# A change to a kernel

A Trainium2 kernel in raw Bass. Each change is traced through the code before it is run; then its result is given, and at the end why.

## The inputs

From the reference program:

~~~python
kernel_name = 'mk_gnn_resnorm_d4_gnn_r32_20a787'
~~~

The reference program's inputs, by name, type and shape:

~~~text
x: float32 [6250, 64]
src: int32 [100000]
dst: int32 [100000]
edge_attr_32: float32 [100000, 32]
edge_type_2: int32 [100000]
L0_gnn_relation_emb: float32 [2, 64]
L0_gnn_att_w: float32 [128, 1]
L0_gnn_att_b: float32 [1]
L0_gnn_W_w: float32 [64, 64]
L0_gnn_W_b: float32 [64]
L1_gnn_W_std: float32 [64, 64]
L1_gnn_a_src_std: float32 [64]
L1_gnn_a_dst_std: float32 [64]
L1_gnn_b_std: float32 [64]
L1_gnn_W_skip: float32 [128, 64]
L1_gnn_a_src_skip: float32 [64]
L1_gnn_a_dst_skip: float32 [64]
L1_gnn_b_skip: float32 [64]
L2_gnn_Wq: float32 [64, 64]
L2_gnn_bq: float32 [64]
L2_gnn_Wk: float32 [64, 64]
L2_gnn_bk: float32 [64]
L2_gnn_Wf: float32 [64, 64]
L2_gnn_bf: float32 [64]
L3_gnn_Wq: float32 [3, 64, 64]
L3_gnn_Wk: float32 [3, 64, 64]
L3_gnn_Wv: float32 [3, 64, 64]
L3_gnn_Wo: float32 [3, 64, 64]
L3_gnn_We: float32 [3, 32, 4]
L3_gnn_Wem: float32 [3, 160, 32]
L3_gnn_bem: float32 [3, 32]
L3_gnn_gn: float32 [3, 64]
L3_gnn_bn: float32 [3, 64]
L3_gnn_ge: float32 [3, 32]
L3_gnn_be: float32 [3, 32]
~~~

## The kernel

This version passes the check below. Parts that the changes do not touch are left out, as marked.

~~~python
from contextlib import ExitStack, contextmanager
import math
import numpy as np
import concourse.bass as bass
from concourse import mybir
F32 = mybir.dt.float32
I32 = mybir.dt.int32
BF16 = mybir.dt.bfloat16
F32R = mybir.dt.float32r
ALU = mybir.AluOpType
ACT = mybir.ActivationFunctionType
AX = mybir.AxisListType
P = 128
N, E, D, DE, NH = 6250, 100000, 64, 32, 4
C = -(-N // P)
NP = P * C
K = 28
CHUNKS = 28
KT = K * CHUNKS
# ... lines 20 to 22 left out
REP = 4
# ... lines 24 to 27 left out
class Link:
    def __init__(self, eng, sem, base=0):
        self.eng, self.sem, self.base, self.n = eng, sem, base, 0
    def __call__(self, ins):
        self.n += 1
        ins.then_inc(self.sem, 1)
        self.eng.wait_ge(self.sem, self.base + self.n)
# ... lines 35 to 110 left out
def flat(ap):
    return ap.rearrange("p a b -> p (a b)")
# ... lines 113 to 118 left out
COLUMN_RING = 2
NG = 7
KEY_W = KT // NG
# ... lines 122 to 132 left out
    return (work, later), (halves, dict(pairs=[P, 2, ADDED, P], hot_pe=[P, PE_COLS, P], heads=[P, 2, PE_COLS, D]))
# ... lines 134 to 140 left out
        first, keys = ph.shared("keys", dict(turn=[P, KT], turned=[P, NG, P]), dict(keys=[P, K, P]))
# ... lines 142 to 144 left out
        later.update(sc_neg=ph.sbuf("sc_neg", [P, CHUNKS, PE_COLS])[:], sc_c=ph.sbuf("sc_c", [P, CHUNKS, PE_COLS])[:],
                     sc_s=ph.sbuf("sc_s", [P, CHUNKS, PE_COLS])[:], sc_rel=ph.sbuf("sc_rel", [P, CHUNKS, PE_COLS])[:])
# ... lines 147 to 149 left out
        g.before, g.after = ph.sbuf("before", [P, P]), ph.sbuf("after", [P, P])
# ... lines 151 to 153 left out
def prepare(nc, g, a, ph, banks, tiles, halves, later):
# ... lines 155 to 159 left out
    b_rows, turn, turned, sc_neg, sc_c, sc_s, sc_rel = (later[n] for n in "b_rows turn turned sc_neg sc_c sc_s sc_rel".split())
# ... lines 161 to 178 left out
    sums = ph.sbuf("sums", [P, 4, C])
# ... lines 180 to 249 left out
        link = Link(v, s["dve_link"])
# ... lines 251 to 310 left out
        for part, ids in enumerate((hi_f, lo_f)):
# ... lines 312 to 361 left out
    def _(pe):
# ... lines 363 to 379 left out
        for i, (r0, r1) in enumerate(KEY_TURNS):
            mm = nc.tensor.transpose(ps_turn[i], flat(set_row[:])[:, r0:r1], g.ident[:])
# ... lines 382 to 384 left out
        for i in range(NG):
            mm = nc.tensor.transpose(ps_edge[:, i * P:(i + 1) * P], turn[:, i * KEY_W:(i + 1) * KEY_W], g.ident[:])
# ... lines 387 to 394 left out
def layer0_edges(nc, g, a, ph, banks, tiles, ready):
# ... lines 396 to 405 left out
    b_rows, pairs, earlier, sums, prod, keys = (tiles[n] for n in "b_rows pairs earlier sums prod keys".split())
    found_d, member_c, member_s, xa, hot_pe, heads = (
        tiles[n] for n in "found_d member_c member_s xa hot_pe heads".split())
# ... lines 409 to 436 left out
    LINKS = 11
# ... lines 438 to 468 left out
    def _(v):
# ... lines 470 to 496 left out
        def spread_column(q0, i):
            slot = i % COLUMN_RING
# ... lines 499 to 503 left out
        def one(chunk, t, b, before):
# ... lines 505 to 525 left out
            first = b_f[:, b, :, 0]
            link(nc.vector.scalar_tensor_tensor(first, g.seed[:, 0:D], g.same[:, bass.ds(chunk * K, 1)], first,
                                                ALU.mult, ALU.add))
            for f0, f1 in SPREAD:
                part = flat(b_f[:, b, f0:f1, :])
# ... lines 531 to 577 left out
    def _(pe):
        pe.wait_ge(s["hot_opened"], 1)
        for acc in ps_acc:
            mm = nc.tensor.matmul(acc, row_hot[:, 0, 0:P], flat(column[:, 0, 0])[:, 0:acc.shape[1]], start=True, stop=False)
        mm.then_inc(s["column_used"], COLUMN_RING)
        def add_column(q0, i, end=False):
            slot = i % COLUMN_RING
            pe.wait_ge(s["column_done"], q0 + i + 1)
            pe.wait_ge(s["row_hot_made"], q0 + i + 1)
            for j, acc in enumerate(ps_acc):
                for part in range(2):
                    mm = nc.tensor.matmul(acc, row_hot[:, slot, j * P:(j + 1) * P],
                                          flat(column[:, slot, part])[:, 0:acc.shape[1]], start=False, stop=end and part == 1)
            mm.then_inc(s["closed" if end else "column_used"], 1)
        def one(chunk, t, b, before):
# ... lines 593 to 599 left out
            for i in range(PE_COLS):
                mm = nc.tensor.matmul(ps_d[:, i, :], hot_pe[:, i, :], dot[:], start=True, stop=True)
# ... lines 602 to 605 left out
            for r, (k0, k1) in enumerate(SG):
                pe.wait_ge(s["bank_taken"], ROUNDS * chunk + r + 1)
                for k in range(k0, k1):
                    mm = nc.tensor.matmul(ps_one[:, (k - k0) * D:(k - k0 + 1) * D],
# ... lines 610 to 616 left out
    def _(act):
# ... lines 618 to 622 left out
        nc.scalar.copy(b_f[:, 0], b_rows[:, 0].rearrange("p k f -> p f k")).then_inc(s["b_turned"], 1)
        act.wait_ge(s["row_hot"], 1)
        act.wait_ge(s["hot_opened"], 1)
        def hot_row(chunk, i):
            slot = i % COLUMN_RING
# ... lines 628 to 635 left out
        def one(chunk, t, b, before):
            def rows(i0, i1):
# ... lines 638 to 644 left out
            for r, (k0, k1) in enumerate(SG):
# ... lines 646 to 650 left out
                nc.scalar.copy(flat(sums[:, b, k0:k1, :]), ps_one[:, 0:(k1 - k0) * D]).then_inc(s["bank_taken"], 1)
# ... lines 652 to 657 left out
            nc.scalar.copy(b_f[:, 1 - b], b_rows[:, 1 - b].rearrange("p k f -> p f k")).then_inc(s["b_turned"], 1)
# ... lines 659 to 668 left out
    def _(gp):
# ... lines 670 to 679 left out
        with gp.Fori(0, LOOPS) as t:
            for b in range(2):
# ... lines 682 to 684 left out
                for k in range(ADDED):
# ... lines 686 to 691 left out
                    gp.indirect_dma_start(g.d_acc[r][:, :], offset(idx[:, b, k:k + 1]), sums[:, b, k, :], None,
# ... lines 693 to 695 left out
                gp.wait_ge(added[b][r], 16 * (PER * LOOPS + 1))
        gp.wait_ge(s["x_spread"], 16 * C)
# ... lines 698 to 704 stand in the diff
KF = 2 * D
KF_RING = 3
HOT_RING = 2
AHEAD = 2
STEPS = AHEAD + CHUNKS
SETS = 7
SET = C // SETS
# ... lines 712 to 715 left out
def edge_tiles(kind, update=False, clear=None, cols=None, **_):
    X = COLS.get(kind, 0)
    multi_kind = kind == "multi"
    H = NH if multi_kind else 1
    R = D + 2 * H
    TW = {"gat": D + 2, "dot": 2 * D, "multi": 2 * D + DE if update else 2 * D}[kind]
    BW = {"gat": 1, "dot": D, "multi": D + DE if update else D}[kind]
    EW = DE if kind == "multi" else 1
    tiles = dict(b_f=[P, 2, BW, K], values=[P, 2, R, K], state=[P, K, R], e_rows=[P, 2, K, EW],
                 e_T=[P, K // 4 if kind == "multi" else 1, P], sq=[P, K, EW],
                 zeros=[P, 96])
    tiles.update(mx=[D + H, P + 1], sm=[D + H, P + 1], fac=[D + H, 2, P])
    if cols and multi_kind:
        del tiles["sq"], tiles["zeros"]
        tiles.update(em_out=[P, K, EW], prod=[P, K, D])
    elif kind == "multi":
        tiles.update(em_rows=[P, 1, K, EW], em_out=[P, K, EW])
    if kind != "dot" and not (cols and multi_kind):
        tiles.update(b_rows=[P, K, BW], prod=[P, K, D if multi_kind else 1])
    if kind == "gat":
        tiles.update(found=[P, X // 2, TW, SET])
    return dict(rows=[P, 2, K, TW]), tiles
class Picks:
    def __init__(self, nc, g, ph, kind, ahead, cols=None):
        X = self.X = cols or COLS[kind]
        self.ahead, self.first = ahead, AHEAD - ahead
        self.wide = kind == "dot"
        self.ring = kind == "multi"
# ... lines 744 to 765 left out
def one_hots(nc, g, act, pk, n, place, first=False):
    if not first:
        act.wait_ge(pk.s["cols_done"], pk.X * (n - 2))
# ... lines 769 to 773 left out
def one_hots_end(nc, act, pk, n, place):
    X = pk.X
    act.wait_ge(pk.s["hot_link"], n)
    for i0, i1 in ((0, X // 2), (X // 2, X)):
        part = pk.hot[:, place, i0:i1].rearrange("p x s e -> p (x s e)")
        last = nc.scalar.activation(part, part, ACT.Relu, bias=1.0, scale=-1.0)
    last.then_inc(pk.s["hot_made"], 1)
def half_hots(nc, g, act, pk, n, m, first=False):
# ... lines 782 to 789 left out
    part = pk.hot[:, m].rearrange("p x s e -> p (x s e)")
    nc.scalar.activation(part, part, ACT.Relu, bias=1.0, scale=-1.0).then_inc(pk.s["hot_made"], 1)
def column_hot(nc, g, act, pk, n, i, slot, first=False):
    q = pk.X * (n - 1) + i
    if not first:
        act.wait_ge(pk.s["cols_done"], 2 * (q - 1))
    act.wait_ge(pk.s["keys_loaded"], 16 * n)
    for j in range(SETS):
        last = nc.scalar.activation(pk.hot[:, slot, j, :].rearrange("p (a e) -> p a e", a=2), pk.keys[:, i], ACT.Abs,
                                    bias=g.row[:, j * SET:j * SET + 1], scale=-1.0)
    last.then_inc(pk.s["hot_link"], 1)
    act.wait_ge(pk.s["hot_link"], q + 1)
    part = pk.hot[:, slot].rearrange("p s e -> p (s e)")
    nc.scalar.activation(part, part, ACT.Relu, bias=1.0, scale=-1.0).then_inc(pk.s["hot_made"], 1)
def split_set(nc, g, v, pk, j, heads, part):
    link = Link(v, pk.s["pair_link"], j)
# ... lines 806 to 813 left out
def edges(nc, g, ph, banks, rows, tiles, ready, kind, pk=None, a=None, update=False, clear=None, ahead=0, cols=None):
    H = NH if kind == "multi" else 1
    FZ = D + H
    R = FZ + H
# ... lines 818 to 822 left out
    BW = spread.shape[1]
    seed0 = D + 1 if kind == "gat" else 0
    states = g.d_e72 if kind == "multi" else g.d_e66
    multi = kind == "multi"
    EW = DE if multi else 1
    G4 = K // 4
    HALVES = ((0, 4), (4, G4))
    wide_rows = kind != "gat"
    MR = SPREAD_ROWS if wide_rows else 1
# ... lines 832 to 834 left out
    ring = multi and pk is not None
# ... lines 836 to 842 left out
    X = pk.X if pk else 0
# ... lines 844 to 851 left out
    rows = rows["rows"]
    b_f, values, state, e_rows, e_T = (tiles[n] for n in "b_f values state e_rows e_T".split())
    sq, zeros = (None, None) if ring else (tiles["sq"], tiles["zeros"])
    dot = kind == "dot"
    if dot:
        b_rows = g.h[:, 0:K, :]
        lent = views(flat(g.proj[:]), dict(prod=[P, K, D], found=[P, KF, SET]))
# ... lines 859 to 879 left out
    if X:
        picks, keys, hot, member = pk.s, pk.keys[:], pk.hot, pk.member
# ... lines 882 to 887 left out
        elif ring:
            ps_half = [banks[:, i, 0:SET * HALF] for i in (3, 7)]
# ... lines 890 to 892 left out
    ps_eT, ps_em, ps_both, ps_same, ps_w, ps_keep = (
# ... lines 894 to 910 left out
    def e_columns(b, q):
        return e_rows[:, b, 4 * q:4 * q + 4, :].rearrange("p k f -> p (k f)")
# ... lines 913 to 921 left out
    def _(sp):
# ... lines 923 to 928 left out
        if ring:
            sp.wait_ge(picks["hot_made"], X)
            sp.dma_start(keys, step_keys(g, X, 2 + AT).rearrange("p (x a e) -> p x a e", a=2, e=P // 2)
                         ).then_inc(picks["keys_loaded"], 16)
        for n in range(2, 2 if not X or ring else 3 if dot else AH + 4):
            sp.wait_ge(picks["hot_made"], HB * (n - 1))
            sp.dma_start(keys, step_keys(g, X, n + AT)).then_inc(picks["keys_loaded"], 16)
# ... lines 936 to 944 left out
        def one(t, b, more):
            chunk = 2 * t + b
            cols = bass.ds(chunk * K, K)
            if multi:
# ... lines 949 to 951 left out
                sp.dma_start(e_rows[:, b], edge_rows(g.d_edge)[:, cols, :]).then_inc(s["e_loaded"][b], 16)
# ... lines 953 to 958 left out
            if X and more:
                sp.sem_inc(s["sp_steps"], 1)
                if ring:
                    sp.wait_ge(picks["hot_made"], X * (chunk + 2))
                    sp.dma_start(keys, step_keys(g, X, chunk + 3 + AT).rearrange("p (x a e) -> p x a e", a=2, e=P // 2)
                                 ).then_inc(picks["keys_loaded"], 16)
                elif dot:
                    sp.wait_ge(picks["hot_made"], 2 * (chunk + 2))
                    sp.dma_start(keys, step_keys(g, X, chunk + 3 + AT)).then_inc(picks["keys_loaded"], 16)
                else:
                    sp.wait_ge(picks["hot_made"], chunk + AH + 3)
                    sp.dma_start(keys, step_keys(g, X, chunk + AH + 4 + AT)).then_inc(picks["keys_loaded"], 16)
# ... lines 971 to 984 left out
    def _(gp):
# ... lines 986 to 1002 left out
        if ring:
            gp.wait_ge(s["b_turned"], CHUNKS + 2)
            gp.wait_ge(picks["cols_taken"], 2 * X * CHUNKS)
            nc.gpsimd.tensor_copy(g.h, g.x).then_inc(s["h_kept"], 1)
# ... lines 1007 to 1016 stand in the diff
            act.wait_ge(s["we_product"], chunk + 1)
            if ring:
                nc.scalar.copy(flat(we_rows[:]), ps_logits).then_inc(s["we_ready"], 1)
                return
            for i, q0, q1 in THIRDS:
                cp = nc.scalar.copy(we_rows[:, 4 * q0:4 * q1, :].rearrange("p (q k) h -> p q (k h)", k=4),
                                    product(i, q0, q1)[:, :, 0:16])
            cp.then_inc(s["we_ready"], 1)
        def save_product(chunk, cols):
# ... lines 1026 to 1031 left out
            cp.then_inc(s["em_copied"], 1)
            act.wait_ge(s["em_copied"], chunk + 2)
            act.dma_start(edge_rows(g.d_em)[:, cols, :], em_out[:]).then_inc(s["em_stored"][0], 16)
        def turn_b(chunk, b):
            act.wait_ge(s["b_loaded"], 16 * (chunk + 1))
            nc.scalar.copy(b_f[:, b], b_rows[:].rearrange("p k f -> p f k")).then_inc(s["b_turned"], 1)
        act.dma_start(prime[0:1, 0:1], g.d_x[0:1, 0:1]).then_inc(s["stored"], 16)
        for n in range(2, AH + 3 if X and kind == "gat" else 2):
            one_hots(nc, g, act, pk, n, n % 2, n == 2)
            one_hots_end(nc, act, pk, n, n % 2)
        for b in range(2):
            if update:
# ... lines 1044 to 1051 stand in the diff
        for b in range(2):
            turn_b(b, b)
# ... lines 1054 to 1067 stand in the diff
                nc.scalar.activation(norm, norm, ACT.Gelu_apprx_tanh).then_inc(s["gelu_done"], 1)
                act.wait_ge(s["centred"], chunk + 1)
# ... lines 1070 to 1072 left out
                turn_e(chunk)
# ... lines 1074 to 1080 left out
            if kind == "gat" and more:
# ... lines 1082 to 1088 left out
                wide = nc.scalar.activation(keep[:, h * FR:(h + 1) * FR, 1:], mid(factors[:, 0, h, 1:], FR), ACT.Exp)
            wide.then_inc(s["factors_wide"], 1)
# ... lines 1091 to 1098 stand in the diff
                act.wait_ge(s["q_done"], chunk + 1)
            else:
                act.wait_ge(s["spread_done"], (PARTS + 1) * (chunk + 1) + 1)
            if update:
# ... lines 1103 to 1106 left out
            nc.scalar.copy(state[:, :, 0:FA], values[:, b, 0:FA, :].rearrange("p f k -> p k f"))
            act.wait_ge(s["states_done"], chunk + 1)
            nc.scalar.copy(state[:, :, FA:], values[:, b, FA:, :].rearrange("p f k -> p k f")).then_inc(s["states_turned"], 1)
            act.wait_ge(s["states_turned"], chunk + 3)
            act.dma_start(edge_rows(states)[:, cols, :], state[:]).then_inc(s["stored"], 16)
# ... lines 1112 to 1119 stand in the diff
        act.wait_ge(s["stored"], 16 * (CHUNKS + 1))
        for b in range(2):
            if update:
# ... lines 1123 to 1126 left out
    def _(pe):
        def columns(n, place, first=False):
            pe.wait_ge(picks["hot_made"], n)
            for i in range(X):
                users = [x for x in range(X) if bank_of[x] == bank_of[i]]
                if i > users[0]:
                    pe.wait_ge(picks["cols_taken"], X * (n - 1) + users[0] + 1)
                elif not first:
                    pe.wait_ge(picks["cols_taken"], X * (n - 2) + users[-1] + 1)
                for j in range(SETS):
                    for part in range(2):
                        mm = nc.tensor.matmul(ps_cols[i], hot[:, place, i, j, :], flat(g.pair[:, part, j]),
                                              start=(j, part) == (0, 0), stop=(j, part) == (SETS - 1, 1))
                mm.then_inc(picks["cols_done"], 1)
        def wide_columns(n, first=False):
            for i in range(X):
                pe.wait_ge(picks["hot_made"], 2 * (n - 1) + i // 2 + 1)
                if not first or i >= 2:
                    pe.wait_ge(picks["cols_taken"], X * (n - 1) + i - 1)
                for h in range(2):
                    for j in range(SETS):
                        for part in range(2):
                            mm = nc.tensor.matmul(ps_cols[i][:, h], hot[:, i // 2, i % 2, j, :],
# ... lines 1150 to 1171 stand in the diff
            with pe.Fori(0, LOOPS - 1) as t:
                for b in range(2):
                    wide_columns(2 * t + b + 2)
            wide_columns(CHUNKS)
            pe.wait_ge(picks["cols_taken"], X * CHUNKS)
        elif X:
            pe.wait_ge(picks["pairs_made"], SETS)
# ... lines 1179 to 1184 left out
        def join_tails():
            pe.wait_ge(s["tails_wide"], 1)
            if multi:
                pe.wait_ge(s["em_copied"], CHUNKS + 1)
            nc.tensor.transpose(ps_t[0:FZ, 0:P], g.tail[:, 0:FZ], g.ident[:])
            nc.tensor.transpose(ps_t[0:FZ, P:2 * P], wide[:], g.ident[:]).then_inc(s["tails_turned"], 1)
            pe.wait_ge(s["tails_joined"], 1)
            nc.tensor.transpose(ps_b[:, 0:FZ], sm[:, 0:P], g.ident[0:FZ, 0:FZ])
            nc.tensor.transpose(ps_b[:, FZ:2 * FZ], mx[:, 0:P], g.ident[0:FZ, 0:FZ]).then_inc(s["tails_given"], 1)
# ... lines 1194 to 1196 left out
        pe.wait_ge(s["loaded"], 16 * (2 if update else 1))
        def turn(n, b):
            for half, (q0, q1) in enumerate(HALVES):
                if half:
                    pe.wait_ge(s["e_copied"], 2 * n + 1)
                for q in range(q0, q1):
                    mm = nc.tensor.transpose(ps_eT[:, (q - q0) * P:(q - q0 + 1) * P],
                                             e_columns(b, q), g.ident[:])
                mm.then_inc(s["e_turned"], 1)
        def sums(chunk, b, round_):
            pe.wait_ge(s["em_copied"], chunk + 1)
            pe.wait_ge(s["em_spread"], chunk + 1)
            for i, (q0, q1) in enumerate(HALVES):
                nc.tensor.matmul(ps_em[:, i, 0:(q1 - q0) * P], g.ident[:],
                                 b_f[:, b, D:D + DE, 4 * q0:4 * q1].rearrange("p f k -> p k f"), start=True, stop=False)
            pe.wait_ge(s["em_loaded"][0], 16 * (chunk + 1))
            for i, (q0, q1) in enumerate(HALVES):
                mm = nc.tensor.matmul(ps_em[:, i, 0:(q1 - q0) * P], g.ident[:], em_rows[:, 0, 4 * q0:4 * q1, :],
                                      start=False, stop=False)
            mm.then_inc(s["norm_filled"], 1)
            pe.wait_ge(s["gathered"][b], 16 * KG * (round_ + 1))
            for i, (q0, q1) in enumerate(HALVES):
# ... lines 1219 to 1241 stand in the diff
            return
        with pe.Fori(0, LOOPS) as t:
            for b in range(2):
                chunk = 2 * t + b
                if update:
                    sums(chunk, b, t)
                    pe.wait_ge(s["e_ready"][b], t + 1)
                else:
                    pe.wait_ge(s["e_loaded"][b], 16 * (t + 1))
                turn(chunk, b)
                pe.wait_ge(s["em_copied"], chunk + 1)
                for i, q0, q1 in THIRDS:
                    for q in range(q0, q1):
                        if q % 4 == 0:
                            pe.wait_ge(s["e_copied"], 2 * chunk + q // 4 + 1)
                        mm = nc.tensor.matmul(ps_both[:, i, (q - q0) * (16 + P):(q - q0 + 1) * (16 + P)], e_T[:, q, :], w_cat[:],
                                              start=True, stop=True)
                mm.then_inc(s["we_product"], 1)
        join_tails()
    LINKS = {"gat": 6, "dot": 12, "multi": 17 if update else 11}[kind] + (1 + X if dot else 1 + 2 * X if ring else 3 if X else 0)
    @block.vector
    def _(v):
        def wide_take(n, buf, i, link):
# ... lines 1265 to 1267 left out
            v.wait_ge(picks["cols_done"], X * (n - 1) + i + 1)
            nc.vector.tensor_tensor(found.rearrange("p (h w) c -> p h w c", h=2),
                                    ps_cols[i].rearrange("p h (w c) -> p h w c", c=SET),
                                    member[:, i].unsqueeze(1).unsqueeze(1).to_broadcast([P, 2, HALF, SET]),
                                    ALU.mult).then_inc(picks["cols_taken"], 1)
            v.wait_ge(picks["cols_taken"], X * (n - 1) + i + 1)
            link(nc.vector.tensor_reduce(rows[:, buf, KG + i, :], found, AX.X, ALU.add))
        def ring_take(n, buf, i, link):
            q = X * (n - 1) + i
            if i == 0:
                link(nc.vector.tensor_tensor(member, mid(g.iota[:, 0:SET], X),
                                             bc(g.in_set[:, n + AT - 1, PICKED - X:], SET), ALU.is_equal))
            for h in range(2):
                v.wait_ge(picks["cols_done"], 2 * q + h + 1)
                nc.vector.tensor_tensor(found, ps_half[h].rearrange("p (w c) -> p w c", c=SET),
                                        mid(member[:, i], HALF), ALU.mult).then_inc(picks["cols_taken"], 1)
                v.wait_ge(picks["cols_taken"], 2 * q + h + 1)
                link(nc.vector.tensor_reduce(rows[:, buf, KG + i, h * HALF:(h + 1) * HALF], found, AX.X, ALU.add))
        def take(n, buf, at, i0, i1, link):
# ... lines 1287 to 1289 left out
            for i in range(i0, i1):
                v.wait_ge(picks["cols_done"], X * (n - 1) + i + 1)
                nc.vector.tensor_tensor(found[:, i - i0], ps_cols[i].rearrange("p (w c) -> p w c", c=SET),
                                        mid(member[:, i], TW), ALU.mult).then_inc(picks["cols_taken"], 1)
            v.wait_ge(picks["cols_taken"], X * (n - 1) + i1)
            link(nc.vector.tensor_reduce(rows[:, buf, at + i0:at + i1, :], found[:, 0:i1 - i0], AX.X, ALU.add))
# ... lines 1296 to 1299 left out
        if dot:
            link = Link(v, s["first_link"])
            for i in range(X):
# ... lines 1303 to 1310 stand in the diff
        if clear is not None:
            nc.vector.memset(zeros[:], 0.0).then_inc(s["zeros_set"], 1)
# ... lines 1313 to 1322 left out
        v.sem_inc(s["em_copied"], 1)
# ... lines 1324 to 1326 left out
        def spread_value(chunk, b, start, before):
            v.wait_ge(s["b_turned"], chunk + 1)
            first = b_f[:, b, :, 0]
# ... lines 1330 to 1332 left out
            part = flat(b_f[:, b])
            nc.vector.tensor_tensor_scan(part, g.same[:, bass.ds(start, K)], part, 0.0,
                                         ALU.mult, ALU.add).then_inc(s["spread_done"], 1)
        def first_q(chunk, b):
            v.wait_ge(s["b_turned"], chunk + 1)
            v.wait_ge(s["carried"], chunk + 1)
            first = b_f[:, b, 0:D, 0]
# ... lines 1340 to 1354 left out
        def first_em(chunk, b, before):
            v.wait_ge(s["b_turned"], chunk + 1)
            first = b_f[:, b, D:, 0]
            nc.vector.scalar_tensor_tensor(first, before, g.same[:, bass.ds(chunk * K, 1)], first,
                                           ALU.mult, ALU.add).then_inc(s["em_first"], 1)
        def spread_em(chunk, b):
            v.wait_ge(s["em_first"], chunk + 1)
            v.wait_ge(s["mask_ready"], chunk + 1)
            for f0 in range(D, BW, MR):
                part = flat(b_f[:, b, f0:f0 + MR, :])
# ... lines 1365 to 1379 left out
        if update:
            first_em(0, 0, g.seed[:, D:BW])
            spread_em(0, 0)
        if kind == "gat":
# ... lines 1384 to 1390 stand in the diff
                first_q(chunk, b)
                link(spread_q(b, 0))
                if update:
# ... lines 1394 to 1399 left out
            if update:
# ... lines 1401 to 1404 left out
                v.wait_ge(s["e_loaded"][b], 16 * (t + 1))
# ... lines 1406 to 1456 left out
            v.wait_ge(s["logits_done"], chunk + 1)
            v.wait_ge(s["states_turned"], chunk + 1)
# ... lines 1459 to 1465 stand in the diff
            nc.vector.tensor_copy(V[:, D:FZ, :], weights)
            nc.vector.tensor_tensor(V[:, 0:D, :].rearrange("p (h d) k -> p h d k", h=H),
                                    G[:, :, v0:v0 + D].rearrange("p k (h d) -> p h d k", h=H),
                                    weights.unsqueeze(2).to_broadcast([P, H, HF, K]),
# ... lines 1470 to 1477 stand in the diff
            nc.vector.tensor_tensor(given[:, 0:D].rearrange("p (h d) -> p h d", h=H),
                                    before[:, 0:D].rearrange("p (h d) -> p h d", h=H),
                                    bc(first_f[:], HF), ALU.mult)
# ... lines 1481 to 1486 stand in the diff
                                             ALU.mult, ALU.add)
            for f0, f1, m in SCANS:
                last = nc.vector.tensor_tensor_scan(flat(V[:, f0:f1, :]), flat(keep[:, m:m + f1 - f0, :]),
                                                    flat(V[:, f0:f1, :]), 0.0, ALU.mult, ALU.add)
# ... lines 1491 to 1493 left out
            v.wait_ge(s["states_done"], chunk + 1)
# ... lines 1495 to 1503 stand in the diff
        pairs(v, one)
# ... lines 1505 to 1508 left out
        link = Link(v, s["join_link"])
# ... lines 1510 to 1521 left out
PART_BUFS = 2
TURNS = ((0, 4), (4, GC))
assert C == NG * GC and GC <= 8
def node_tiles(kind, width=D, extra=False, w_o=None, out_w=0, out=None, lent=False, **_):
    R = D + 2 * (NH if kind == "multi" else 1)
    summing = kind == "sum"
    tiles = dict(agg=[P, C, D], part=[P, PART_BUFS if summing else 1, 2, REP, GC * D if summing else 1],
# ... lines 1529 to 1537 stand in the diff
def nodes(nc, g, ph, banks, turned, tiles, kind, rows=None, bias=None, gelu=False, renew=False, w_o=None, h_norm=None, copy=None,
          store=None,
          width=D, weights=None, from_sbuf=False, extra=False, out_w=0, out=None, tables=(),
          spread=None, seed=None, pk=None, lent=False):
    H = NH if kind == "multi" else 1
    FZ = D + H
    R = FZ + H
    states = g.d_e72 if kind == "multi" else g.d_e66
    gat, multi, summing = kind == "gat", kind == "multi", kind == "sum"
    norm = renew or not gat
# ... lines 1548 to 1550 left out
    PARTS, BUFS = 2 * REP, PART_BUFS
# ... lines 1552 to 1559 left out
    place = {o: i for i, o in enumerate(order)}
    per = 512 // out_w if out_w else GC
    pieces = [(k, min(k + per, GC)) for k in range(0, GC, per)]
    NB = len(pieces)
    kin = width + (1 if extra else 0)
    groups = GROUPS
    loads = [x for x in (w_o, h_norm, bias, None if from_sbuf else weights) if x is not None]
    s = ph.signals("dve_link scanned tails_exp boundary written loaded ones_set shifted "
                   "exp_done summed gelu_done mixed activated var_ready rooted normed turned turn_copied stored "
                   "multiplied result_copied tabled spread_done seeded kf0 kf1 kf2 "
# ... lines 1570 to 1576 stand in the diff
    fac2 = ph.sbuf("fac2", [P, 2, FZ])
    both = ph.sbuf("both", [P, FZ])
# ... lines 1579 to 1583 left out
    ls = ph.sbuf("ls", [P, 3, GC])
    share = ph.sbuf("share", [P, 2, GC])
# ... lines 1586 to 1591 left out
    ps_turn, ps_mix, ps_out = (banks[:, 1], banks[:, 2]), banks[:, 3], banks[:, 4:4 + NB]
    fresh = rows[:, :, width - D:width] if gat and not renew else agg
    block = ph.now
    def tables_stored(eng):
# ... lines 1596 to 1598 left out
        eng.wait_ge(s["tabled"], 16 * (len(tables) - (1 if lent else 0)) * NG)
    @block.sync
    def _(sp):
# ... lines 1602 to 1607 left out
        def load_sums(j):
            for ty in range(2):
                for r in range(REP):
                    sums = table_rows(g.d_acc[r][ty * NP:(ty + 1) * NP, :])[:, slice(*groups[j]), :]
                    sp.dma_start(part[:, j % BUFS, ty, r, :].rearrange("p (c f) -> p c f", f=D),
                                 sums).then_inc(s[f"collected{j}"], 16)
# ... lines 1614 to 1632 left out
        if summing:
            for j in range(BUFS, NG):
                sp.wait_ge(s["summed"], j - BUFS + 1)
# ... lines 1636 to 1648 left out
    def _(v):
        link = Link(v, s["dve_link"])
# ... lines 1651 to 1668 left out
        def finish(j):
            cols = slice(*groups[j])
            v.wait_ge(s[f"collected{j}"], 16 * (PARTS if summing else GC))
            if summing:
                sums = part[:, j % BUFS]
                link(nc.vector.tensor_tensor(sums[:, :, 0:2], sums[:, :, 0:2], sums[:, :, 2:4], ALU.add))
                link(nc.vector.tensor_tensor(sums[:, :, 0], sums[:, :, 0], sums[:, :, 1], ALU.add))
                for ty in range(2):
                    by_node = sums[:, ty, 0].rearrange("p (c f) -> p c f", f=D)
                    last = nc.vector.tensor_tensor(by_node, by_node, bc(g.attention[:, ty, cols], D), ALU.mult)
# ... lines 1679 to 1686 stand in the diff
                    v.wait_ge(s["summed"], j)
                link(nc.vector.tensor_scalar(rec[:], st[:, cols, D:D + H], 1e-9, None, ALU.add))
                link(nc.vector.reciprocal(rec[:], rec[:]))
                for h in range(H):
                    w = D // H
                    last = nc.vector.tensor_tensor(agg[:, cols, h * w:(h + 1) * w],
                                                   st[:, cols, h * w:(h + 1) * w], bc(rec[:, :, h], w), ALU.mult)
                last.then_inc(s["summed"], 1)
# ... lines 1695 to 1709 left out
            nc.vector.tensor_tensor(fresh[:, cols, :], own[:], mid(bias_sb[:], GC), ALU.add).then_inc(s["summed"], 1)
        def normalise(j, n=0):
# ... lines 1712 to 1716 left out
            elif summing:
                v.wait_ge(s["activated"], j + 1)
# ... lines 1719 to 1722 left out
            else:
                v.wait_ge(s["summed"], j + 1)
# ... lines 1725 to 1742 left out
        def split(j):
            v.wait_ge(s["result_copied"], NB * (j + 1))
            part = kf[:, j % KF_RING] if lent else g.proj[:, slice(*groups[j]), :]
# ... lines 1746 to 1764 left out
    def _(act):
        if not summing:
            act.wait_ge(s["scanned"], 1)
            nc.scalar.activation(flat(fac2[:]), flat(fac2[:]), ACT.Exp).then_inc(s["tails_exp"], 1)
# ... lines 1769 to 1781 left out
        def functions(j):
            cols = slice(*groups[j])
            if gat:
                act.wait_ge(s["shifted"], j + 1)
                nc.scalar.activation(flat(share[:]), flat(share[:]), ACT.Exp).then_inc(s["exp_done"], 1)
            if gelu:
                act.wait_ge(s["summed"], j + 1)
# ... lines 1789 to 1792 left out
        def copy_turned(step, j):
# ... lines 1794 to 1796 left out
            for i, (k0, k1) in enumerate(TURNS):
                act.wait_ge(s["turned"], 2 * place[step, j] + i + 1)
                nc.scalar.copy(flat(turned_T[0:w, j % 2, k0:k1, :]),
                               ps_turn[i][0:w, 0:(k1 - k0) * P]).then_inc(s["turn_copied"], 1)
# ... lines 1801 to 1808 stand in the diff
        if mix:
            copy_turned("mix", 0)
        before_projection(0)
        for j in range(NG):
# ... lines 1813 to 1816 left out
            if lent and j >= KF_RING:
                act.wait_ge(s[f"kf{j % KF_RING}"], 16 * (j // KF_RING))
                act.wait_ge(pk.s["pairs_made"], j - KF_RING + 1)
            for k, (k0, k1) in enumerate(pieces if out_w else ()):
                act.wait_ge(s["multiplied"], NB * j + k + 1)
                if lent:
                    result = ps_out[:, k, 0:(k1 - k0) * out_w].rearrange("p (c w) -> p c w", w=out_w)
                    nc.scalar.copy(kf[:, j % KF_RING, k0:k1, :], result[:, :, 0:KF])
                    nc.scalar.copy(out[:, j * GC + k0:j * GC + k1, :], result[:, :, KF:]).then_inc(s["result_copied"], 1)
# ... lines 1826 to 1832 left out
    def _(pe):
# ... lines 1834 to 1837 left out
        for p, (step, j) in enumerate(order):
# ... lines 1839 to 1841 left out
            for i, (k0, k1) in enumerate(TURNS):
                if p:
                    pe.wait_ge(s["turn_copied"], 2 * p - 1 + i)
                for k in range(k0, k1):
                    mm = nc.tensor.transpose(ps_turn[i][0:w, (k - k0) * P:(k - k0 + 1) * P],
                                             src[:, j * GC + k, :], g.ident[:])
                mm.then_inc(s["turned"], 1)
            pe.wait_ge(s["turn_copied"], 2 * p + 2)
            if step == "mix":
                if j and summing:
                    pe.wait_ge(s["activated"], j)
                elif j:
                    pe.wait_ge(s["var_ready"], norms * (j - 1) + 1)
                for k in range(GC):
                    mm = nc.tensor.matmul(ps_mix[:, k * D:(k + 1) * D], agg_T[:, j % 2, k, :], w_o_sb[:],
                                          start=True, stop=True)
                mm.then_inc(s["mixed"], 1)
            else:
                for n, (k0, k1) in enumerate(pieces):
                    if j:
                        pe.wait_ge(s["result_copied"], NB * (j - 1) + n + 1)
                    for k in range(k0, k1):
                        mm = nc.tensor.matmul(ps_out[:, n, (k - k0) * out_w:(k - k0 + 1) * out_w],
                                              rows_T[:, j % 2, k, :], weights if from_sbuf else w_sb[:],
                                              start=True, stop=True)
                    mm.then_inc(s["multiplied"], 1)
# ... lines 1868 to 1891 left out
    return dict(s, copied=NB * NG)
def layer(nc, g, node, edge=None):
    with phase(nc) as ph:
        turned, rows = ph.shared("turned", *[f for f, _ in (node_tiles(**node), edge_tiles(**edge) if edge else ({}, {}))])
        wide, chunk = ph.shared("wide", *[f for _, f in (node_tiles(**node), edge_tiles(**edge) if edge else ({}, {}))])
        banks = ph.psum("banks", [P, 8, 512])[:]
        ph.now = ph.block()
        pk = Picks(nc, g, ph, edge["kind"], edge["ahead"], edge.get("cols")
                   ) if edge and (edge["kind"] in COLS or "cols" in edge) else None
        ready = nodes(nc, g, ph, banks, turned, wide, pk=pk, **node)
        if edge:
            edges(nc, g, ph, banks, rows, chunk, ready, pk=pk, **edge)
class Graph:
    pass
def build(nc, a, out):
    g = Graph()
    with ExitStack() as ctx:
# ... lines 1909 to 1914 left out
        g.ident, g.iota = sb("ident", [P, P]), sb("iota", [P, P])
        g.pcol = sb("pcol", [P, 1])
        g.row = sb("row", [P, C])
        g.same, g.cut = sb("same", [P, KT + 2 * K]), sb("cut", [P, KT])
# ... lines 1919 to 1940 left out
        with scratch(nc, "proj", [P, C, D + 2]) as proj:
          g.proj = proj
          with scratch(nc, "pair", [P, 2, SETS, D + 2, SET], F32R) as pair:
            g.pair = pair
# ... lines 1945 to 1951 stand in the diff
                              **dict(gat, weights=g.gat_w[:, 0, :])), dict(kind="gat", clear=g.d_b96, ahead=2))
          layer(nc, g, dict(kind="gat", rows=g.x, bias=a["b_skip"], renew=True, lent=True, weights=a["l2_w"], extra=True,
                            out_w=3 * D, tables=[(g.d_t128, 0, 2 * D), (g.d_q64, 2 * D, 3 * D)],
                            spread=(g.d_b64, 2 * D, 3 * D), seed=(g.d_q64, D)), dict(kind="dot", a=a, ahead=0))
        layer(nc, g, dict(kind="dot", rows=g.x, lent=True, weights=a["l3_w0"], extra=True, out_w=192,
                          tables=[(g.d_t128, 0, 128), (g.d_q64, 128, 192)], spread=(g.d_b64, 128, 192),
                          seed=(g.d_q64, D)), dict(kind="multi", a=w_edges(0), ahead=0, cols=MULTI_COLS))
        with nc.Fori(0, 2) as i:
            layer(nc, g, dict(kind="multi", rows=g.h, w_o=a["w_o"][i], h_norm=a["h_norm"][i], weights=a["l3_w"][i + 1],
# ... lines 1961 to 1963 left out
        layer(nc, g, dict(kind="multi", w_o=a["w_o"][2], h_norm=a["h_norm"][2], store=out))
# ... lines 1965 to 2026 left out
~~~

## The check

Each version is built for the chip and then run in the instruction-level simulator with its race detector on. The run must end, and the outputs must be finite and agree with the reference within bounds. A version can fail by a data race, a semaphore race, a deadlock, NaN or inf, wrong values, a read of memory that it has not written, or a refusal by the build. The simulator fills memory that was never written with NaN and refuses most reads of bytes that still belong to an earlier tile.

## Change 1, to the kernel above

~~~diff
--- before.py
+++ after.py
@@ -698,7 +698,6 @@
 GC = C // NG
 GROUPS = [(j * GC, (j + 1) * GC) for j in range(NG)]
 COLS = {"gat": 8, "dot": 4}
-FIRST_COLS = 7
 MULTI_COLS = 3
 PICKED = max(COLS.values())
 HALF = D
@@ -1007,10 +1006,13 @@
             gp.wait_ge(s["h_kept"], 1)
     @block.scalar
     def _(act):
+        def turn_half(n, half):
+            q0, q1 = HALVES[half]
+            act.wait_ge(s["e_turned"], 2 * n + half + 1)
+            nc.scalar.copy(flat(e_T[:, q0:q1, :]), ps_eT[:, 0:(q1 - q0) * P]).then_inc(s["e_copied"], 1)
         def turn_e(n):
-            for half, (q0, q1) in enumerate(HALVES):
-                act.wait_ge(s["e_turned"], 2 * n + half + 1)
-                nc.scalar.copy(flat(e_T[:, q0:q1, :]), ps_eT[:, 0:(q1 - q0) * P]).then_inc(s["e_copied"], 1)
+            for half in range(2):
+                turn_half(n, half)
         def widen_mask(start):
             nc.scalar.copy(same_w[:, :, 1:], mid(g.same[:, bass.ds(start + 1, K - 1)], MR)).then_inc(s["mask_ready"], 1)
         def copy_logits(chunk):
@@ -1044,8 +1046,9 @@
                 act.dma_start(prime[0:1, 2 + b:3 + b], g.d_x[0:1, 0:1]).then_inc(s["e_stored"][b], 16)
         if multi:
             act.dma_start(prime[0:1, 4:5], g.d_x[0:1, 0:1]).then_inc(s["em_stored"][0], 16)
-        for i in range(HOT_RING, X if ring else 0):
-            column_hot(nc, g, act, pk, 1, i, i % HOT_RING)
+        if ring:
+            for q in range(HOT_RING, 2 * X - 1):
+                column_hot(nc, g, act, pk, q // X + 1, q % X, q % HOT_RING)
         act.wait_ge(s["state_init"], 1)
         if wide_rows:
             widen_mask(0)
@@ -1054,14 +1057,16 @@
         if dot:
             half_hots(nc, g, act, pk, 2, 0)
         if ring:
-            for i in range(HOT_RING):
-                column_hot(nc, g, act, pk, 2, i, (X + i) % HOT_RING)
+            turn_e(0)
+            column_hot(nc, g, act, pk, 2, X - 1, (2 * X - 1) % HOT_RING)
         def one(t, b, more):
             chunk = 2 * t + b
             cols = bass.ds(chunk * K, K)
             if dot and (more or b == 0):
                 half_hots(nc, g, act, pk, chunk + 2, 1)
-            if multi and not update:
+            if ring and more:
+                column_hot(nc, g, act, pk, chunk + 3, 0, (X * b) % HOT_RING)
+            if multi and not update and not ring:
                 turn_e(chunk)
             if update:
                 act.wait_ge(s["pre_ready"], chunk + 1)
@@ -1091,8 +1096,11 @@
             if multi:
                 save_product(chunk, cols)
             if ring and (more or b == 0):
-                for i in range(HOT_RING, X):
-                    column_hot(nc, g, act, pk, chunk + 2, i, (X * (b + 1) + i) % HOT_RING)
+                turn_half(chunk + 1, 0)
+                if more:
+                    for i in range(1, X - 1):
+                        column_hot(nc, g, act, pk, chunk + 3, i, (X * b + i) % HOT_RING)
+                turn_half(chunk + 1, 1)
             if kind == "gat" and more:
                 one_hots_end(nc, act, pk, chunk + AH + 3, (b + AH + 1) % 2)
             if wide_rows:
@@ -1112,8 +1120,7 @@
             if dot and more:
                 half_hots(nc, g, act, pk, chunk + 3, 0)
             if ring and more:
-                for i in range(HOT_RING):
-                    column_hot(nc, g, act, pk, chunk + 3, i, (X * (b + 2) + i) % HOT_RING)
+                column_hot(nc, g, act, pk, chunk + 3, X - 1, (X * b + X - 1) % HOT_RING)
         pairs(act, one)
         act.wait_ge(s["tails_shifted"], 1)
         nc.scalar.activation(flat(fac[:]), flat(fac[:]), ACT.Exp).then_inc(s["tails_exp"], 1)
@@ -1150,22 +1157,22 @@
                                                   flat(pk.pair[:, part, j, h * HALF:(h + 1) * HALF, :]),
                                                   start=(j, part) == (0, 0), stop=(j, part) == (SETS - 1, 1))
                 mm.then_inc(picks["cols_done"], 1)
-        def ring_columns(n, b, first=False):
-            for i in range(X):
-                q = X * (n - 1) + i
-                pe.wait_ge(picks["hot_made"], q + 1)
-                for h in range(2):
-                    if not first or i:
-                        pe.wait_ge(picks["cols_taken"], 2 * (q - 1) + h + 1)
-                    for j in range(SETS):
-                        for part in range(2):
-                            mm = nc.tensor.matmul(ps_half[h], hot[:, (X * b + i) % HOT_RING, j, :],
-                                                  flat(pk.pair[:, part, j, h * HALF:(h + 1) * HALF, :]),
-                                                  start=(j, part) == (0, 0), stop=(j, part) == (SETS - 1, 1))
-                    mm.then_inc(picks["cols_done"], 1)
+        def ring_column(n, i, slot, first=False):
+            q = X * (n - 1) + i
+            pe.wait_ge(picks["hot_made"], q + 1)
+            for h in range(2):
+                if not first:
+                    pe.wait_ge(picks["cols_taken"], 2 * (q - 1) + h + 1)
+                for j in range(SETS):
+                    for part in range(2):
+                        mm = nc.tensor.matmul(ps_half[h], hot[:, slot, j, :],
+                                              flat(pk.pair[:, part, j, h * HALF:(h + 1) * HALF, :]),
+                                              start=(j, part) == (0, 0), stop=(j, part) == (SETS - 1, 1))
+                mm.then_inc(picks["cols_done"], 1)
         if ring:
             pe.wait_ge(picks["pairs_made"], SETS)
-            ring_columns(1, 0, True)
+            for q in range(2 * X - 1):
+                ring_column(q // X + 1, q % X, q % HOT_RING, q == 0)
         elif dot:
             pe.wait_ge(picks["pairs_made"], SETS)
             wide_columns(1, True)
@@ -1219,23 +1226,41 @@
                 mm = nc.tensor.matmul(ps_em[:, i, 0:(q1 - q0) * P], g.ident[:], rows[:, b, 4 * q0:4 * q1, 0:DE],
                                       start=False, stop=True)
             mm.then_inc(s["pre_ready"], 1)
-        def with_picks(t, b, more):
-            chunk = 2 * t + b
-            pe.wait_ge(s["e_loaded"][b], 16 * (t + 1))
-            turn(chunk, b)
-            pe.wait_ge(s["em_copied"], chunk + 1)
+        def turn_part(n, b, half):
+            q0, q1 = HALVES[half]
+            if half:
+                pe.wait_ge(s["e_copied"], 2 * n + 1)
+            for q in range(q0, q1):
+                mm = nc.tensor.transpose(ps_eT[:, (q - q0) * P:(q - q0 + 1) * P], e_columns(b, q), g.ident[:])
+            mm.then_inc(s["e_turned"], 1)
+        def edge_product(n):
+            pe.wait_ge(s["em_copied"], n + 1)
             for i, (q0, q1) in enumerate(HALVES):
+                pe.wait_ge(s["e_copied"], 2 * n + i + 1)
                 for q in range(q0, q1):
-                    if q % 4 == 0:
-                        pe.wait_ge(s["e_copied"], 2 * chunk + q // 4 + 1)
                     nc.tensor.matmul(ps_em[:, i, (q - q0) * P:(q - q0 + 1) * P], e_T[:, q, :], w_cat[:, 16:],
                                      start=True, stop=True)
                     mm = nc.tensor.matmul(ps_logits[:, 16 * q:16 * q + 16], e_T[:, q, :], w_cat[:, 0:16],
                                           start=True, stop=True)
             mm.then_inc(s["we_product"], 1)
+        def with_picks(t, b, more):
+            chunk = 2 * t + b
             if more or b == 0:
-                ring_columns(chunk + 2, b + 1)
+                ring_column(chunk + 2, X - 1, (X * (b + 1) + X - 1) % HOT_RING)
+                pe.wait_ge(s["e_loaded"][1 - b], 16 * (t + b + 1))
+                turn_part(chunk + 1, 1 - b, 0)
+                if more:
+                    ring_column(chunk + 3, 0, (X * b) % HOT_RING)
+                turn_part(chunk + 1, 1 - b, 1)
+                edge_product(chunk + 1)
+            if more:
+                for i in range(1, X - 1):
+                    ring_column(chunk + 3, i, (X * b + i) % HOT_RING)
         if ring:
+            pe.wait_ge(s["e_loaded"][0], 16)
+            for half in range(2):
+                turn_part(0, 0, half)
+            edge_product(0)
             pairs(pe, with_picks)
             pe.wait_ge(picks["cols_taken"], 2 * X * CHUNKS)
             join_tails()
@@ -1303,8 +1328,8 @@
                 wide_take(1, 0, i, link)
         if ring:
             link = Link(v, s["first_link"])
-            for i in range(X):
-                ring_take(1, 0, i, link)
+            for q in range(2 * X - 1):
+                ring_take(q // X + 1, q // X, q % X, link)
         if not X or dot or ring:
             v.wait_ge(ready["spread_done"], 16 * C)
             v.wait_ge(ready["seeded"], 16)
@@ -1384,7 +1409,7 @@
             take(AH + 1, 0, KG, EARLY, X, link)
         def one(t, b, more):
             chunk = 2 * t + b
-            link = Link(v, s["dve_link"], chunk * LINKS)
+            link = Link(v, s["dve_link"], chunk * LINKS - (2 * X - 1 if ring and not more and b else 0))
             G, B, V = rows[:, b], b_f[:, b].rearrange("p f k -> p k f"), values[:, b]
             cut_c = g.cut[:, bass.ds(chunk * K, K)]
             if wide_rows:
@@ -1459,7 +1484,7 @@
             nc.vector.tensor_copy(V[:, FZ:R, :], maxima[:, :, 1:])
             nc.vector.tensor_copy(maxima[:, :, 0:1], maxima[:, :, K:K + 1])
             if ring and (more or b == 0):
-                ring_take(chunk + 2, 1 - b, 0, link)
+                ring_take(chunk + 2, 1 - b, X - 1, link)
             if kind == "gat" and (more or b == 0):
                 take(chunk + AH + 2, 1 - b, KG, 0, EARLY, link)
             v.wait_ge(s["exps_done"], chunk + 1)
@@ -1470,8 +1495,6 @@
                                     ALU.mult).then_inc(s["rows_used"][b], 1)
             if dot and (more or b == 0):
                 wide_take(chunk + 2, 1 - b, 1, link)
-            if ring and (more or b == 0):
-                ring_take(chunk + 2, 1 - b, 1, link)
             if update:
                 spread_em(chunk + 1, 1 - b)
             before = values[:, 1 - b, 0:FZ, K - 1]
@@ -1481,6 +1504,8 @@
             link(nc.vector.tensor_tensor(given[:, D:FZ], before[:, D:FZ], first_f[:], ALU.mult))
             v.wait_ge(s["rows_used"][b], t + 2)
             link(nc.vector.tensor_tensor(V[:, 0:FZ, 0], V[:, 0:FZ, 0], given[:], ALU.add))
+            if ring and more:
+                ring_take(chunk + 3, b, 0, link)
             v.wait_ge(s["factors_wide"], chunk + 1)
             if multi:
                 nc.vector.tensor_tensor_scan(flat(V[:, D:FZ, :]), flat(keep_z), flat(V[:, D:FZ, :]), 0.0,
@@ -1495,9 +1520,9 @@
             if dot and (more or b == 0):
                 wide_take(chunk + 2, 1 - b, 2, link)
                 wide_take(chunk + 2, 1 - b, 3, link)
-            elif ring and (more or b == 0):
-                for i in range(2, X):
-                    ring_take(chunk + 2, 1 - b, i, link)
+            elif ring and more:
+                for i in range(1, X - 1):
+                    ring_take(chunk + 3, b, i, link)
             elif kind == "gat" and (more or b == 0):
                 take(chunk + AH + 2, 1 - b, KG, EARLY, X, link)
             assert link.n == LINKS or not more, (kind, update, link.n)
@@ -1529,9 +1554,10 @@
                  st=[P, C, 1 if summing else R], own=[P, 1 if summing else GC, D], tmp=[P, GC, D + 2])
     if lent:
         tiles.update(tmp=[P, GC, KF], out=[P, C, out_w - KF], kf=[P, KF_RING, GC, KF])
-        del tiles["agg"]
     elif out is None and out_w:
         tiles["out"] = [P, C, out_w]
+    if lent or summing:
+        del tiles["agg"]
     turned = dict(agg_T=[D + 1 if summing else D, 2 if w_o is not None else 1, GC, P],
                   rows_T=[width + (1 if extra else 0), 2, GC, P])
     return turned, tiles
@@ -1570,7 +1596,7 @@
                    + " ".join(f"collected{j}" for j in range(NG)), prefix="node_")
     agg_T, rows_T = turned["agg_T"], turned["rows_T"]
     part, st, own, heads = (tiles[n] for n in "part st own tmp".split())
-    agg = g.h if lent else tiles["agg"]
+    agg = g.h if lent or summing else tiles["agg"]
     tmp = heads[:, :, 0:D]
     wide = ph.sbuf("wide", [P, FZ])
     edge_state = ph.sbuf("edge_state", [P, R])
@@ -1679,8 +1705,8 @@
                 link(last)
                 by_node = sums[:, 1, 0].rearrange("p (c f) -> p c f", f=D)
                 link(nc.vector.tensor_tensor(by_node, by_node, g.h[:, cols, :], ALU.add))
-                nc.vector.tensor_tensor(agg[:, cols, :].rearrange("p c f -> p (c f)"), sums[:, 0, 0],
-                                        sums[:, 1, 0], ALU.add).then_inc(s["summed"], 1)
+                totals = sums[:, :, 0].rearrange("p t (c f) -> p t c f", f=D)
+                nc.vector.tensor_tensor(agg[:, cols, :], totals[:, 0], totals[:, 1], ALU.add).then_inc(s["summed"], 1)
                 return
             if not gat:
                 if j:
@@ -1801,8 +1827,8 @@
         def before_projection(j):
             if summing:
                 act.wait_ge(s["mixed"], j + 1)
-                nc.scalar.activation(agg[:, slice(*groups[j]), :].rearrange("p c f -> p (c f)"),
-                                     ps_mix[:, 0:GC * D], ACT.Tanh).then_inc(s["activated"], 1)
+                nc.scalar.activation(agg[:, slice(*groups[j]), :], ps_mix[:, 0:GC * D].rearrange("p (c f) -> p c f", f=D),
+                                     ACT.Tanh).then_inc(s["activated"], 1)
             if mix and j + 1 < NG:
                 copy_turned("mix", j + 1)
             functions(j)
@@ -1945,7 +1971,7 @@
             gat = dict(out=proj, out_w=D + 2, from_sbuf=True, tables=[(g.d_t66, 0, D + 2)],
                        spread=(g.d_b1, D + 1, D + 2), seed=(g.d_t66, D + 2))
             std = dict(gat, weights=g.gat_w[0:D, 1, :])
-            layer(nc, g, dict(kind="sum", rows=g.x, w_o=a["l0_w"], **std), dict(kind="gat", ahead=0, cols=FIRST_COLS))
+            layer(nc, g, dict(kind="sum", rows=g.x, w_o=a["l0_w"], **std), dict(kind="gat", ahead=0))
             with nc.Fori(0, 3):
                 layer(nc, g, dict(kind="gat", rows=g.h, bias=a["b_std"], gelu=True, **std), dict(kind="gat", ahead=2))
             layer(nc, g, dict(kind="gat", rows=g.xh, bias=a["b_std"], gelu=True, width=2 * D,
~~~

### Trace

1. The diff, hunk by hunk.
- `FIRST_COLS` goes. Layer 0's gat edges drop `cols=FIRST_COLS`, so X goes from 7 to 8.
- ACT: `turn_e` is split into `turn_half` (`e_turned`, `e_copied`, `ps_eT`, `e_T`).
- ACT: `column_hot` calls are re-spaced (slots of `hot`; `hot_link`, `hot_made`, `keys_loaded`, `cols_done`), and `turn_e(0)` moves ahead of the loop.
- PE: `ring_columns` becomes `ring_column`. The prologue runs 2X-1 columns, and transposes and products run one chunk earlier (`ps_half`, `ps_eT`, `ps_em`, `ps_logits`, `we_product`).
- DVE: `ring_take` calls move, writing `rows`, `member` and `found`. The `dve_link` base loses 2X-1 in the last trip.
- Nodes: for `summing`, `agg` becomes `g.h`, with 3-D operands for the final add and the Tanh.

2. Column sequence. X=3, HOT_RING=2, q = 3(n-1)+i. PE prologue: q=0..4, slots 0,1,0,1,0. Chunk c then issues (c+2,2), (c+3,0), (c+3,1), which is q=3c+5, 3c+6, 3c+7.
- The slots are `(X*(b+1)+X-1)%2` = (3b+5)%2, then 3b%2 and (3b+1)%2. Each equals q%2, since c and b have the same parity.
- Chunk 25 ends at (28,1), q=82. Chunk 26 has `more` false and b=0 and issues (28,2), q=83. Chunk 27 issues none. The total is 84.
- ACT: q=2..4, then 5 by `column_hot(2, X-1, ...)`, then 3c+6, 3c+7, 3c+8 per chunk, ending at 83 in chunk 25. q=0,1 are made in code left out, as the earlier loop starting at HOT_RING also assumed. The sequences agree.

3. Can a hot slot be overwritten while PE reads it? `column_hot` waits `cols_done` >= 2(q-1), meaning columns 0..q-2 are done, and q-2 is the slot's last user. At q=4 the count is 6, columns 0..2. PE's matmuls complete in program order (the Trainium skill, "TensorE: Matmul & The Clock Gate"), so the increment on the last matmul covers the others.

4. Keys have one buffer. n=2 loads after `hot_made` >= 3. In SP's `one`, n=c+3 loads after `hot_made` >= 3(c+2), so every hot of n=c+2 has been made. ACT's q=3 waits `keys_loaded` 32, and SP issues that load once q=2 is made. q=3c+6 in ACT's `one(c)` needs the load whose gate, q=3c+5, closed at the end of ACT's `one(c-1)`, or at q=5 before the loop. No cycle there.

5. `ps_half` reuse: `cols_taken` >= 2(q-1)+h+1 means half h of q-1 is taken. DVE takes q=0..4 in its prologue, then per chunk (c+2,2), (c+3,0), (c+3,1): the same order as PE. `member` is rewritten at i==0 only after (c+2,2), and the link on the previous reduce stands between. In the prologue the rewrite at q=3 follows q=2's links.

6. Does `ring_take(chunk + 3, b, 0, link)` destroy rows of chunk c still in use? It writes `rows[:, b, KG]`, chunk c's own buffer. The last printed read of G is the weighting multiply, which increments `rows_used[b]`. The line `v.wait_ge(s["rows_used"][b], t + 2)` precedes the new take. The i=1 take comes later still. In the prologue, n=2 lands in buffer 1, whose bytes share the phase tile with `rows_T`. Its `cols_done` wait follows PE's node matmuls in program order, the same guard buffer 0 has.

7. Link counts. `LINKS` = 11+1+6 = 18. A full chunk has takes of 2, 3 and 2 links, 7 = 1+2X. Chunk 26 has only the 2 links of (28,2), 13 in all. Chunk 27's base must be 26*18+13 = 481, and 27*18-5 = 481. It agrees.

8. Transposes a chunk early. PE before the loop: `e_loaded[0]` >= 16, half 0, `e_copied` >= 1, half 1, then `edge_product(0)`. ACT serves it with `turn_e(0)` before q=5, and PE needs only q=0..4 before it.
- `edge_product(0)` needs `em_copied` >= 1, which is `v.sem_inc(s["em_copied"], 1)`.
- Chunk 1, half 0 writes `ps_eT` with no wait of its own. `edge_product(0)` already waited `e_copied` >= 2 on the same queue, so both earlier copies are done. Half 1 waits 2n+1 = 3.
- `e_T`: ACT's `turn_half(1,0)` waits `e_turned` >= 3, which follows product 0's matmuls.
- `ps_em` and `ps_logits`: product c+1 waits `em_copied` >= c+2, from `save_product(c)`, after `copy_logits(c)` on ACT's strict FIFO.

9. `e_loaded[1-b]` >= 16(t+b+1): b=0 gives chunk 2t+1, the (t+1)th load of buffer 1; b=1 gives chunk 2t+2, the (t+2)th of buffer 0. SP must reach its `one(c+1)` while ACT is in `one(c)`. The printed wait between them, `hot_made` >= 3(c+2), is met by ACT's `one(c-1)`. The waits around the `e_rows` load are left out.

10. Deadlock in the middle of a trip, c=2?
- ACT makes q=12, copies logits, does the exps, saves the product, then waits `e_turned` >= 7.
- PE needs column 11 (taken through q=10 in DVE's `one(1)`), then half 0 of chunk 3.
- PE's column 12 needs q=11 taken; DVE does that before `exps_done`.
- ACT's copy gives `e_copied` 7, its q=13 needs `cols_done` 24 (through 11), and PE's half 1 gives `e_turned` 8.
- DVE's take of q=12 follows the `given` add and needs nothing from PE beyond column 12. PE's column 13 follows that take. Every wait has an earlier producer.
- At chunk 26, both engines turn chunk 27; at chunk 27 neither turns anything.

11. PSUM banks: `turn_part(c+1, ..., 0)` can now run beside ACT's read of `ps_logits` for chunk c, since its column waits no longer depend on chunk c's exps. This is a collision only if `ps_logits` and `ps_eT` share a bank; their placement is left out. Nothing printed shows sharing.

12. `agg` as `g.h` in the sum layer. `by_node += g.h[:, cols, :]` is linked before the add that overwrites the same columns. Groups j touch disjoint columns. Is old `g.h` wanted later? The next layers use `rows=g.h` with `fresh` equal to it, written in `finish`. `sums[:, :, 0]` is [P,2,448], viewed as [P,2,7,64], so `totals[:, 0]` is [P,7,64], as is `agg[:, cols, :]`. The Tanh reads PSUM 448 columns as [P,7,64]. Legal, and safe for a strided `g.h`.

13. X=8 with `ahead=0`: `edge_tiles` already sized `found` by `COLS["gat"]`=8, and the other gat layers run 8 columns. The removed `agg` is 49*64*4 = 12544 bytes; one more column costs 7*128*4 = 3584 per hot place plus small keys. The total cannot be formed. No printed use of `FIRST_COLS` remains.

14. Weighing. No printed line yields a fault. The riskiest new access is the take into chunk c's own `rows` buffer, closed by the `rows_used` wait. What stays open is unseen: SP's waits near the `e_rows` load, the banks of `ps_logits` and `ps_eT`, and space in layer 0. The forecast is that the version passes.

Verdict before the run: it passes the check (chance of passing: 80 in 100).

### Result

The version passed the check.

## Why change 1 passed

A near version deadlocked:

~~~text
DeadlockException: Deadlock detected!
simulate(): machine quiescent with 16 timeline(s) still parked — deadlock:
  core 0 I-14564: parked on SemWait { wait: SyncWait { sync_type: semaphore, id: 228, ant_name: Some("edge_b_turned"), wait_mode: sem_ge_imm, wait_value: Some(30), wait_reg: None }, receive_overhead_ns: 8 }
  core 0 I-14888: parked on SemWait { wait: SyncWait { sync_type: semaphore, id: 232, ant_name: Some("edge_q_done"), wait_mode: sem_ge_imm, wait_value: Some(28), wait_reg: None }, receive_overhead_ns: 8 }
[cut]
~~~

From that version to this one:

~~~diff
--- before.py
+++ after.py
@@ -1410,5 +1410,5 @@
         def one(t, b, more):
             chunk = 2 * t + b
-            link = Link(v, s["dve_link"], chunk * LINKS)
+            link = Link(v, s["dve_link"], chunk * LINKS - (2 * X - 1 if ring and not more and b else 0))
             G, B, V = rows[:, b], b_f[:, b].rearrange("p f k -> p k f"), values[:, b]
             cut_c = g.cut[:, bass.ds(chunk * K, K)]
~~~

The easiest place to break was the running count of `dve_link`. `Link` waits for `self.base + self.n`, and the base assumes that every earlier chunk made `LINKS` increments. In the ring that is 11+1+6 = 18.

The change uses columns a chunk earlier, so the takes thin out at the end. A full chunk makes takes of 2, 3 and 2 links. Chunk 26 has `more` false and b=0, so only `ring_take(chunk + 2, 1 - b, X - 1, link)` runs, for 2 links. It makes 11+2 = 13, five short. `assert link.n == LINKS or not more` lets that through.

Before chunk 27 the semaphore stands at 26*18+13 = 481. The term `- (2 * X - 1 if ring and not more and b else 0)` gives 486-5 = 481.

The near version lacked that term. Its first link in chunk 27 raised the count to 482 and waited for 487, so VectorE stopped there. The message fits: `edge_q_done` with value 28 is `act.wait_ge(s["q_done"], chunk + 1)` at chunk 27, and `edge_b_turned` with value 30 is GpSimd's `CHUNKS + 2`. Both are likely downstream waiters; the printed part does not show VectorE's own parked wait.

The deciding rule comes from the code.

The trace in hindsight. The forecast was right. Step 7 decided it: it counted 18 links per chunk, 13 in chunk 26, and matched 26*18+13 with 27*18-5, both 481. The near run confirms that this line was needed.



Step 9 left open the waits around the `e_rows` load. Step 11 rested on a guess about the banks of `ps_logits` and `ps_eT`, and step 13 could not form the space total. The pass settles that layer 0 fits and that the simulator met no deadlock or conflict there. What a chip does is not run.

To carry over. When work is moved to an earlier loop trip and drops out of the last trips, recount every semaphore base computed as trip number times a constant, especially where the count assertion is waived for those trips.
